# State-space scan, grouped-query attention and two mixture-of-experts blocks

A Trainium2 kernel in raw Bass, and a series of changes to it. Each change is traced through the code, then its result is given.

The kernel builds one list of work items, `p.plan`, in four stages: a scan, a routed feed-forward, attention, and a second routed feed-forward. Each engine walks that list in order and emits only the kinds in its own `work` table. In the attention stage, PE writes scores to banks 0 to 3 and all other products (turns, projections, flips, weighings, outputs) to a `Ring` over banks 4 to 7, and ACT or DVE takes each product out to the arena in SBUF. A product waits in `wait_bank` for the take of the product four places earlier, a taker waits for the ring's `made` count, and `Signal.up` asserts that increments are issued in key order. SP moves the `xa` slots in and out, and a barrier separates the stages.

## The inputs

The reference program's inputs, by name, type and shape:

~~~text
L0_attn_a_x: float32 [8, 512, 512]
L0_attn_a_W_x: float32 [160, 512]
L0_attn_a_W_dt: float32 [512, 128]
L0_attn_a_b_dt: float32 [512]
L0_attn_a_A_log: float32 [512, 16]
L0_attn_a_D_param: float32 [512]
L0_attn_b_Wq: float32 [512, 512]
L0_attn_b_bq: float32 [512]
L0_attn_b_Wk: float32 [128, 512]
L0_attn_b_bk: float32 [128]
L0_attn_b_Wv: float32 [128, 512]
L0_attn_b_bv: float32 [128]
L0_attn_b_Wo: float32 [512, 512]
L0_attn_b_bo: float32 [512]
L0_ffn_gate_w: float32 [64, 512]
L0_ffn_w_gate: float32 [64, 512, 352]
L0_ffn_w_up: float32 [64, 512, 352]
L0_ffn_w_down: float32 [64, 352, 512]
L0_ffn_sw_gate: float32 [512, 704]
L0_ffn_sw_up: float32 [512, 704]
L0_ffn_sw_down: float32 [704, 512]
~~~

## The kernel

This version passes the check below. Parts that the changes do not touch are left out, as marked.

~~~python
from contextlib import ExitStack
import numpy as np
import concourse.bass as bass
from concourse import mybir
FP32 = mybir.dt.float32
BF16 = mybir.dt.bfloat16
I32 = mybir.dt.int32
ALU = mybir.AluOpType
ACT = mybir.ActivationFunctionType
AXIS_X = mybir.AxisListType.X
P = 128
BATCH, SEQ, H = 8, 512, 512
T = BATCH * SEQ
NT = T // P
QT = SEQ // P
HC = H // P
NSTATE, DT_RANK = 16, 128
HEADS, KV_HEADS, HEAD = 16, 4, 32
KV = KV_HEADS * HEAD
REP = HEADS // KV_HEADS
E, TOPK, INTER, CAP = 64, 6, 352, 64
SHARED = 2 * INTER
PAIR = 2 * CAP
NPAIR = E // 2
ROW = H + E
PICKS = CAP // 8
LAST_PICK = 2 * PICKS - 2
NQP = BATCH // 2
EPS = 1e-5
NEG = -1e30
SCALE = float(1.0 / np.sqrt(np.float32(HEAD)))
BANK = 512
ARENA = 52928
NG = 2
Y_BANKS, DA_BANKS, S_BANKS = (0, 1), (2, 3, 4), [5, 6, 7]
GROUPS = NSTATE // NG
STEPS = GROUPS * HC
NSTEP = BATCH * STEPS
HB = 4
NBC = 3
SC = (SHARED + P - 1) // P
LAST_S = SHARED - (SC - 1) * P
OUT = 3
IC = 3
LAST_I = INTER - 2 * P
COLS = P * QT * (QT + 1) // 2
OFFSET = [P * t * (t + 1) // 2 for t in range(QT)]
TURNED_AT = [sum((QT - i) * P for i in range(j)) for j in range(QT)]
FLIPS = ((0,), (1,), (2, 3))
NXA, NSC = 3, 6
DIRECT = (6, 5)
RING_W, RING_X, RING_Y = (5, 4), (3, 2), (4, 2)
BESIDE_SCAN = 7
class Signal:
    def __init__(self, prog, name, keys, by=1, shared=False):
        self.shared = shared
        self.sem = prog.ctx.enter_context(prog.nc.semaphore(name))
        self.name, self.by, self.keys, self.sent = name, by, list(keys), 0
        self.value = {k: (i + 1) * by for i, k in enumerate(self.keys)}
        assert len(self.value) == len(self.keys), name
        prog.signals.append(self)
    def up(self, *key):
        assert self.shared or self.keys[self.sent:self.sent + 1] == [key], (self.name, key, self.sent)
        self.sent += 1
        return self.sem, self.by
class Ring:
    def __init__(self, prog, name, banks, products, takes):
        self.banks, self.products = banks, products
        self.index = {k: i for i, k in enumerate(products)}
        self.made = Signal(prog, name + "_made", products)
        self.taker = {k: e for k, e in takes}
        self.taken_by = {e: Signal(prog, f"{name}_taken_{e}", [k for k, by in takes if by == e])
                         for e in ("act", "dve")}
    def bank(self, *key):
        return self.banks[self.index[key] % len(self.banks)]
    def taken(self, *key):
        return self.taken_by[self.taker[key]]
    def before(self, *key):
        i = self.index[key] - len(self.banks)
        return self.products[i] if i >= 0 else None
class Queue:
    def __init__(self, engine):
        self.engine, self.past = engine, {}
    def wait_ge(self, signal, *key):
        value = signal.value[key]
        if self.past.get(signal.name, 0) < value:
            self.past[signal.name] = value
            self.engine.wait_ge(signal.sem, value)
    def wait_bank(self, ring, *key):
        before = ring.before(*key)
        if before is not None:
            self.wait_ge(ring.taken(*before), *before)
class Arena:
    def __init__(self, base):
        self.base, self.at = base, 0
# ... lines 96 to 110 left out
def over(ap, axis, n):
    v = ap.unsqueeze(axis)
    shape = list(v.shape)
    shape[axis] = n
    return v.to_broadcast(shape)
def step_of(k):
    b, i = divmod(k, STEPS)
    pair, i = divmod(i, 2 * GROUPS)
    g, c = divmod(i, 2)
    return b, 2 * pair + c, g
def step_at(b, c, g):
    return b * STEPS + (c // 2 * GROUPS + g) * 2 + c % 2
def halves(tile, h):
    return tile[:, h * (HC // 2):(h + 1) * (HC // 2), :]
# ... lines 125 to 170 left out
    def run_units():
        for q in range(BESIDE_SCAN):
            while q not in ready:
                yield []
            yield from shared_units(0, [q])
    def is_begun(piece):
        return bool(piece) and piece[-1][0] not in ("hid", "so")
# ... lines 178 to 230 left out
def rest_plan(m, fronted, done, early):
# ... lines 232 to 241 left out
    def quad_of(unit):
        return [i for i in unit if i[0] != "fetch"][0][2]
    def spend(n):
        out = []
        while n > 0 and units and quad_of(units[-1]) in ready:
            out += units.pop()
            n -= 1
        return out
    def front(q):
        for step in front_steps(m, q):
            yield step
        ready.add(q)
        if q + 2 < BATCH:
            yield [("xt_in", m, q + 2)]
# ... lines 256 to 281 left out
    for p in range(NPAIR + 1):
        if p < NPAIR:
            plan += [("up", m, p)]
            plan += [("w_up", m, e + nw) for e in (2 * p, 2 * p + 1) if e + nw < E]
        if p > 0:
            plan += [("down", m, p - 1)]
            plan += [("w_down", m, e + nw) for e in (2 * p - 2, 2 * p - 1) if e + nw < E]
            plan += [("give", m, p - 1, 0)]
        if p < NPAIR:
            plan += [("flip", m, p)]
            if p + 1 < NPAIR:
                plan += [("xturn", m, p + 1)]
            plan += spend(len(units) - left * (NPAIR - 1 - p) // NPAIR)
            if p + 1 + nx < NPAIR:
                plan += [("gather", m, p + 1 + nx)]
        if p > 0:
            plan += [("give", m, p - 1, 1)]
    assert not units
    return plan
def project_steps(b):
    a = ("A", b)
    yield [("stats", a)], []
    yield [("rstd", a)], []
    yield [("apply", a), ("bias", b)], []
    yield [], []
    yield [], []
    for c in range(HC):
        yield [("turn", a, c)], [("turned", a, c)]
    for r in range(REP + 1):
        yield [("proj", b, r)], [("projected", b, r)]
    yield [("values", b)], [("valued", b)]
def out_steps(b):
    for t in range(QT):
        yield [("wo", b, t)], [("x3", b, t)]
def attention_plan():
    plan = [("xa_in", 0), ("attn_w",), ("xa_in", 1)]
    for makes, takes in project_steps(0):
        plan += makes + takes
    nsteps, lag = BATCH * REP * QT, 5
    coming, outs, pending = iter(()), iter(()), []
    for k in range(nsteps + lag + 2 + QT):
        m = k - lag
        flips = [(m // QT, m % QT, j) for j in (0, 2, 1)] if 0 <= m < nsteps else []
        if k < nsteps:
            plan += [("score", k)]
            b = k // (REP * QT)
            if k % (REP * QT) == 0 and b + 1 < BATCH:
                coming = project_steps(b + 1)
            if k % (REP * QT) == 12 and b + 2 < BATCH:
                plan += [("xa_in", b + 2)]
        plan += [i for i in pending if i[0] == "turned"]
        weighs = [m // QT - 1] if m > 0 and m % QT == 0 and m <= nsteps else []
        plan += [("weigh", n) for n in weighs] + [("pflip", *f) for f in flips]
        for c in range(KV_HEADS):
            if k < nsteps:
                plan += [("mask", k, c)]
            if c == 0:
                plan += [("weighed", n) for n in weighs]
            if flips and c < 2:
                plan += [("pcopy", *flips[c])]
        if 0 < k <= nsteps:
            plan += [("divide", k - 1)]
        plan += [i for i in pending if i[0] != "turned"]
        if flips:
            plan += [("pcopy", *flips[2])]
        pending = []
        if weighs and weighs[0] % REP == REP - 1:
            outs = out_steps(weighs[0] // REP)
        for steps in (coming, outs):
            makes, takes = next(steps, ([], []))
            plan += makes
            pending += takes
    assert not pending
    return plan
class Program:
    def __init__(self, nc, ctx, dram):
        self.nc, self.ctx, self.d = nc, ctx, dram
        self.signals = []
        base = ctx.enter_context(nc.sbuf_tensor("arena", [P, ARENA], FP32))
        self.bank = [ctx.enter_context(nc.psum_tensor(f"bank{i}", [P, BANK], FP32)) for i in range(8)]
        scan, done = scan_plan()
        first = rest_plan(0, BESIDE_SCAN, done, (1, 0, 1))
        second = rest_plan(1, 0, [], (3, 3, 1))
        stages = [scan, first, attention_plan(), second]
        self.plan = [("constants",)]
        for i, stage in enumerate(stages):
            self.plan += stage + [("barrier", i)]
        self.memory(Arena(base))
        self.semaphores(stages)
    def memory(self, sb):
        self.ident, self.half = sb.cut([P]), sb.cut([8])
        start = sb.at
        self.x_of, self.norm_of = {}, {}
        self.feed_forward(sb, 0, 8)
        self.turned = [sb.cut([HC, BANK]) for _ in range(2)]
        self.ff_xnT = [{q: self.turned[q % 2] for q in range(BESIDE_SCAN)}, {}]
        after = sb.at
        self.scan_memory(sb)
# ... lines 380 to 389 left out
    def norm_work(self, sb):
        return sb.cut([QT, 6]), sb.cut([QT, 2]), sb.cut([QT]), sb.cut([QT])
# ... lines 392 to 428 left out
        def weights():
            return sb.cut([HC, INTER]), sb.cut([HC, INTER]), sb.cut([IC, H])
# ... lines 431 to 448 left out
    def attention_memory(self, sb):
# ... lines 450 to 453 left out
        self.rope, self.amask = sb.cut([SEQ]), sb.cut([SEQ])
        self.xa = [sb.cut([QT, H]) for _ in range(NXA)]
        self.a_xn, self.a_xnT = sb.cut([QT, H]), sb.cut([HC, SEQ])
        self.qT = [sb.cut([REP, SEQ]) for _ in range(2)]
        self.kT = [sb.cut([SEQ]) for _ in range(2)]
        self.vv = [sb.cut([QT, KV]) for _ in range(2)]
        self.sc = [sb.cut([SEQ]) for _ in range(NSC)]
        self.pr = [sb.cut([KV_HEADS, COLS]) for _ in range(2)]
        self.prT = sb.cut([KV_HEADS, COLS])
        self.nb, self.den, self.rden = (sb.cut([2, KV_HEADS]) for _ in range(3))
        self.yT = sb.cut([REP, SEQ])
        self.a_work = self.norm_work(sb)
    def keys(self, *kinds, parts=None):
        found = [i[1:] for i in self.plan if i[0] in kinds]
        return found if parts is None else [(*k, p) for k in found for p in parts]
    def counter(self, name, *kinds, parts=None, by=1, where=None):
        keys = self.keys(*kinds, parts=parts)
        return Signal(self, name, [k for k in keys if where is None or where(*k)], by)
    def semaphores(self, stages):
        sig = self.counter
        made_by = {"turn": "turn", "bc": "bc", "dtr": "dtr", "dt": "dt", "gate": "gate", "sg": "sg", "su": "su",
                   "sd": "sd", "fold": "fold", "merge": "merge", "lists": "lists", "xturn": "xturn", "down": "down", "proj": "proj",
                   "values": "values", "pflip": "pflip", "weigh": "weigh", "wo": "wo"}
        taken_by = {"turned": ("turn", "act"), "bc_out": ("bc", "act"), "dtr_out": ("dtr", "act"),
                    "dt_out": ("dt", "act"), "logit": ("gate", "act"), "silu": ("sg", "act"), "hid": ("su", "dve"),
                    "so": ("sd", "dve"), "fold": ("fold", "dve"), "merge": ("merge", "dve"), "lists": ("lists", "dve"),
                    "xturn": ("xturn", "dve"),
                    "projected": ("proj", "dve"), "valued": ("values", "dve"), "weighed": ("weigh", "act"),
                    "x3": ("wo", "dve")}
        banks = (S_BANKS, [0, 4, 5, 6, 7], [4, 5, 6, 7], [0, 4, 5, 6, 7])
        self.rings = []
        for i, stage in enumerate(stages):
            products, takes = [], []
            for kind, *key in stage:
                if kind in made_by:
                    products.append((made_by[kind], *key))
                if kind in taken_by:
                    takes.append(((taken_by[kind][0], *key), taken_by[kind][1]))
                elif kind == "pcopy":
                    takes.append((("pflip", *key), "dve" if key[2] == 1 else "act"))
                elif kind == "give" and key[2]:
                    takes.append((("down", *key[:2]), "act"))
            self.rings.append(Ring(self, f"ring{i}", banks[i], products, takes))
        self.stage_done = Signal(self, "stage_done", [(i, n) for i in range(4) for n in range(5)], shared=True)
        self.consts_set = Signal(self, "consts_set", [(i,) for i in range(2)])
        self.summed_up = sig("stats_made", "stats")
        self.varied = sig("varied", "stats")
        self.lifted = sig("var_lifted", "rstd")
        self.rooted = sig("rooted", "rstd", where=lambda n: self.applier(n) == "act")
        self.rstd_made = sig("rstd_made", "rstd")
        norms = [n for n, in self.keys("apply")]
        self.normed_by = {e: Signal(self, "normed_" + e, [(n,) for n in norms if self.applier(n) == e])
                          for e in ("act", "dve", "pool")}
        self.x_in = [sig(f"x_in{s}", "x_in", by=16, where=lambda b, s=s: b % 2 == s) for s in range(2)]
        self.scan_w = sig("scan_w", "scan_w", parts=range(4), by=16)
        self.decay_exp, self.decay_set = sig("decay_exp", "decay_w"), sig("decay_set", "decay_w")
        self.bc_stored = sig("bc_stored", "bc_out", by=16)
        self.soft_exp, self.soft_ln = sig("soft_exp", "soft_exp"), sig("soft_ln", "soft_ln")
        self.dt_ready, self.dtx_ready = sig("dt_ready", "dt_sum"), sig("dtx_ready", "dtx")
# ... lines 513 to 535 left out
        self.route_set = sig("route_set", "route_w", parts=range(2))
        self.pads_out = sig("pads_out", "pads", parts=range(2), by=16)
        steps = ("max", "less", "inv", "score", "top", "six", "marked", "mask")
        self.routed = Signal(self, "routed", [(m, q, s) for m, q in self.keys("route0") for s in steps])
        self.score_exp = sig("score_exp", "route0")
        self.score_out = [sig(f"score_out{s}", "route1", by=16, where=lambda m, q, s=s: q % 2 == s) for s in range(2)]
        self.picked = sig("picked", "fold", "merge", parts=range(LAST_PICK + 1))
        self.slotted = sig("slotted", "merge", parts=range(2))
        self.flip_bank = sig("flip_bank", "lists")
        self.xe_in = [sig(f"xe_in{s}", "gather", by=16, where=lambda m, p, s=s: p % RING_X[m] == s) for s in range(3)]
        self.up_in = [sig(f"up_in{r}", "w_up", parts=range(2), by=16,
                          where=lambda m, e, i, r=r: e % RING_W[m] == r) for r in range(5)]
        self.down_in = [sig(f"down_in{r}", "w_down", parts=range(2), by=16,
                            where=lambda m, e, i, r=r: e % RING_W[m] == r) for r in range(5)]
        self.gate_made, self.up_made = sig("gate_made", "up"), sig("up_made", "up")
        self.gated, self.hidden = sig("gated", "up"), sig("hidden", "up")
        self.flipped, self.hid_turned = sig("flipped", "flip"), sig("hid_turned", "flip")
        self.scaled = sig("scaled", "give", where=lambda m, k, half: half == 0)
        self.xa_in = [sig(f"xa_in{s}", "xa_in", by=16, where=lambda b, s=s: b % NXA == s) for s in range(NXA)]
        self.attn_w = sig("attn_w", "attn_w", parts=range(9), by=16)
        self.amask_set = sig("amask_set", "attn_w", parts=range(2))
        self.biased = sig("biased", "bias")
        self.scored = sig("scored", "score", parts=range(KV_HEADS))
        self.masked, self.exped = sig("masked", "mask"), sig("exped", "mask")
        self.inverted, self.divided = sig("inverted", "divide"), sig("divided", "divide")
        self.x3_stored = [sig(f"x3_stored{s}", "x3", by=16, where=lambda b, t, s=s: t == QT - 1 and b % NXA == s)
                          for s in range(NXA)]
    def norm(self, n):
        if n[0] == "S":
            return self.xin[n[1] % 2], self.s_xn, self.s_work
        if n[0] == "A":
            return self.xa[n[1] % NXA], self.a_xn, self.a_work
        _, m, q = n
        if m == 0 and q < BESIDE_SCAN:
            return self.xin[q % 2], self.s_xn, self.ff[0]["work"]
        return self.ff[m]["xt"][q % 2], self.ff[m]["xn"], self.ff[m]["work"]
    def applier(self, n):
        if n[0] == "A":
            return "pool"
        return "act" if n[0] == "S" or n[0] == "F" and n[1] == 0 and n[2] < BESIDE_SCAN else "dve"
    def normed(self, n):
        return self.normed_by[self.applier(n)]
    def ring_of(self, n):
        if n[0] == "S" or n[0] == "F" and n[1] == 0 and n[2] < BESIDE_SCAN:
            return self.rings[0]
        return self.rings[2 if n[0] == "A" else 1 if n[1] == 0 else 3]
    def turned_to(self, n, c):
        if n[0] == "S":
            return self.s_xnT[n[1] % 2][:, c, :]
        if n[0] == "A":
            return self.a_xnT[:, c, :]
        return self.ff_xnT[n[1]][n[2]][:, c, :]
    def ring_with(self, *key):
        return next(r for r in self.rings if key in r.index)
    def da_bank(self, k, n):
        return DA_BANKS[(k * NG + n) % len(DA_BANKS)]
    def norm_before(self, n):
        mine = [k for k, in self.keys("apply") if self.norm(k)[1] is self.norm(n)[1]]
        i = mine.index(n)
        return mine[i - 1] if i else None
def tensor_engine(p, eng):
    nc, bank, PE = p.nc, p.bank, Queue(eng)
    def constants():
        PE.wait_ge(p.consts_set, 1)
    def barrier(i):
        eng.drain().then_inc(*p.stage_done.up(i, 0))
        PE.wait_ge(p.stage_done, i, 4)
# ... lines 603 to 622 left out
    def bc(b):
        project(b, ("bc", b), slice(DT_RANK, DT_RANK + 2 * NSTATE), 2 * NSTATE)
    def dtr(b):
        project(b, ("dtr", b), slice(0, DT_RANK), DT_RANK)
    def dt(b, c):
        ring = p.rings[0]
        PE.wait_bank(ring, "dt", b, c)
        PE.wait_ge(ring.taken_by["act"], "dtr", b)
        nc.tensor.matmul(bank[ring.bank("dt", b, c)][:, :], p.wdt[:, c * P:(c + 1) * P], p.dtr,
                         start=True, stop=True).then_inc(*ring.made.up("dt", b, c))
    def y_sum(k):
# ... lines 634 to 643 left out
        for n, by in enumerate(("pool", "dve")):
            PE.wait_ge(p.weighted[by], k)
            for t in range(QT):
                i = nc.tensor.matmul(y[:, t * P:(t + 1) * P], w[:, n, t * P:(t + 1) * P], p.ident, is_transpose=True,
# ... lines 648 to 662 left out
    def shared_gate(m, q, j):
# ... lines 664 to 666 left out
        PE.wait_ge(p.shared_w, m, 3)
        PE.wait_ge(turned.taken_by["act"], "turn", ("F", m, q), HC - 1)
        PE.wait_bank(ring, "sg", m, q, j)
        out = bank[ring.bank("sg", m, q, j)]
# ... lines 671 to 706 left out
    def fold(m, i):
        ring, f = p.rings[1 + 2 * m], p.ff[m]
        out = bank[ring.bank("fold", m, i)]
        PE.wait_bank(ring, "fold", m, i)
        PE.wait_ge(p.routed, m, 2 * i + 1, "mask")
        for h in range(2):
            for t in range(QT):
# ... lines 714 to 716 left out
    def merge(m):
        ring, f = p.rings[1 + 2 * m], p.ff[m]
        PE.wait_bank(ring, "merge", m)
        PE.wait_ge(p.picked, m, NQP - 1, LAST_PICK)
        nc.tensor.matmul(bank[ring.bank("merge", m)][0:E, 0:NQP * CAP], p.ident[:, E:2 * E], f["list"][:, 0:NQP * CAP],
                         start=True, stop=True).then_inc(*ring.made.up("merge", m))
# ... lines 723 to 779 left out
    def attn_project(b, r):
        ring = p.rings[2]
        out = bank[ring.bank("proj", b, r)]
        PE.wait_bank(ring, "proj", b, r)
        PE.wait_ge(p.attn_w, 8)
        PE.wait_ge(ring.taken_by["act"], "turn", ("A", b), HC - 1)
        for c in range(HC):
            w = p.wq[:, c, r * P:(r + 1) * P] if r < REP else p.wk[:, c, :]
            i = nc.tensor.matmul(out[:, :], w, p.a_xnT[:, c, :], start=c == 0, stop=c == HC - 1)
        i.then_inc(*ring.made.up("proj", b, r))
    def attn_values(b):
        ring = p.rings[2]
        out = bank[ring.bank("values", b)]
        PE.wait_bank(ring, "values", b)
        for t in range(QT):
            for c in range(HC):
                i = nc.tensor.matmul(out[:, t * P:(t + 1) * P], p.a_xnT[:, c, t * P:(t + 1) * P], p.wv[:, c, :],
                                     start=c == 0, stop=c == HC - 1)
        i.then_inc(*ring.made.up("values", b))
    def score(k):
        n, t = k // QT, QT - 1 - k % QT
        b, r = divmod(n, REP)
        width = (t + 1) * P
        PE.wait_ge(p.rings[2].taken_by["dve"], "values", b)
        if k > 0:
            PE.wait_ge(p.masked, k - 1, KV_HEADS - 1)
        for c in range(KV_HEADS):
            rows = slice(c * HEAD, (c + 1) * HEAD)
            nc.tensor.matmul(bank[c][:, 0:width], p.qT[b % 2][rows, r, t * P:(t + 1) * P],
                             p.kT[b % 2][rows, 0:width], start=True, stop=True).then_inc(*p.scored.up(k, c))
    def probs_flip(n, c, j):
        ring = p.rings[2]
        out = bank[ring.bank("pflip", n, c, j)]
        PE.wait_bank(ring, "pflip", n, c, j)
        PE.wait_ge(p.divided, n * QT + QT - 1)
        width = 0
        for kb in FLIPS[j]:
            for t in range(kb, QT):
                own = p.pr[n % 2][:, c, OFFSET[t] + kb * P:OFFSET[t] + (kb + 1) * P]
                i = nc.tensor.transpose(out[:, width:width + P], own, p.ident)
                width += P
        i.then_inc(*ring.made.up("pflip", n, c, j))
    def weigh(n):
        ring, b = p.rings[2], n // REP
        out = bank[ring.bank("weigh", n)]
        PE.wait_bank(ring, "weigh", n)
        PE.wait_ge(ring.taken_by["act"], "pflip", n, KV_HEADS - 1, 2)
        PE.wait_ge(ring.taken_by["dve"], "pflip", n, KV_HEADS - 1, 1)
        for j in range(QT):
            for c in range(KV_HEADS):
                i = nc.tensor.matmul(out[c * HEAD:(c + 1) * HEAD, j * P:SEQ], p.vv[b % 2][:, j, c * HEAD:(c + 1) * HEAD],
                                     p.prT[:, c, TURNED_AT[j]:TURNED_AT[j] + (QT - j) * P],
                                     start=j == 0, stop=j == QT - 1)
        i.then_inc(*ring.made.up("weigh", n))
    def attn_out(b, t):
        ring = p.rings[2]
        out = bank[ring.bank("wo", b, t)]
        PE.wait_ge(ring.taken_by["act"], "weigh", b * REP + REP - 1)
        PE.wait_bank(ring, "wo", b, t)
        for r in range(REP):
            i = nc.tensor.matmul(out[:, :], p.yT[:, r, t * P:(t + 1) * P], p.wo[:, r, :],
                                 start=r == 0, stop=r == REP - 1)
        i.then_inc(*ring.made.up("wo", b, t))
    work = {"constants": constants, "barrier": barrier, "turn": turn, "bc": bc, "dtr": dtr, "dt": dt, "sum": y_sum,
            "gate": gate, "sg": shared_gate, "su": shared_up, "sd": shared_down, "fold": fold, "merge": merge,
# ... lines 845 to 849 left out
def vector_engine(p, eng):
    nc, bank, V = p.nc, p.bank, Queue(eng)
    def constants():
        V.wait_ge(p.consts_set, 1)
    def barrier(i):
        eng.drain().then_inc(*p.stage_done.up(i, 1))
        V.wait_ge(p.stage_done, i, 4)
    def stats(n):
# ... lines 858 to 860 left out
        elif n[0] == "A":
            V.wait_ge(p.xa_in[n[1] % NXA], n[1])
        elif n[1] == 0 and n[2] < BESIDE_SCAN:
            V.wait_ge(p.x1_added, n[2], HC - 1)
# ... lines 865 to 888 left out
    def decay_w():
        V.wait_ge(p.decay_exp)
        nc.vector.tensor_scalar(p.alog, p.alog, -1.0, None, ALU.mult)
        for c in range(HC):
            i = nc.vector.tensor_scalar(p.diag[:, c, :], p.ident, p.par[:, c, 1:2], None, ALU.mult)
        i.then_inc(*p.decay_set.up())
    def dt_sum(b, h):
        V.wait_ge(p.soft_ln, b, h)
        dt, soft = halves(p.dt[b % 2], h), halves(p.dtx[b % 2], h)
        nc.vector.tensor_tensor(out=dt, in0=dt, in1=soft, op=ALU.add).then_inc(*p.dt_ready.up(b, h))
# ... lines 899 to 911 left out
    def x1(b, c):
        x = p.xin[b % 2][:, :, c * P:(c + 1) * P]
        V.wait_ge(p.y_summed, step_at(b, c, GROUPS - 1))
        nc.vector.tensor_tensor(out=x, in0=x,
                                in1=bank[Y_BANKS[c % 2]][:, :].rearrange("p (t d) -> p t d", t=QT),
                                op=ALU.add).then_inc(*p.x1_added.up(b, c))
# ... lines 918 to 956 left out
    def route1(m, q):
# ... lines 958 to 979 left out
        nc.vector.tensor_scalar(f["mask"][s], marked[:, :, 0:E], -2.0, None,
                                ALU.is_equal).then_inc(*p.routed.up(m, q, "mask"))
    def pick(key, code, out):
        for r in range(PICKS):
# ... lines 984 to 1031 left out
    def expert_hidden(m, k):
# ... lines 1033 to 1037 left out
        nc.vector.tensor_tensor(out=f["hid"], in0=f["sg"], in1=bank[2][:, 0:INTER],
                                op=ALU.mult).then_inc(*p.hidden.up(m, k))
    def attn_w():
        V.wait_ge(p.amask_set, 1)
    def projected(b, r):
        ring = p.rings[2]
        V.wait_ge(ring.made, "proj", b, r)
        V.wait_ge(p.attn_w, 8)
        if b >= 2:
            V.wait_ge(ring.made, "weigh", (b - 1) * REP - 1)
        nc.vector.scalar_tensor_tensor(out=p.qT[b % 2][:, r, :] if r < REP else p.kT[b % 2],
                                       in0=bank[ring.bank("proj", b, r)][:, :],
                                       scalar=p.bq[:, r:r + 1] if r < REP else p.bk[:, 0:1], in1=p.rope,
                                       op0=ALU.add, op1=ALU.mult).then_inc(*ring.taken_by["dve"].up("proj", b, r))
    def valued(b):
        ring = p.rings[2]
        V.wait_ge(ring.made, "values", b)
        nc.vector.tensor_tensor(out=p.vv[b % 2],
                                in0=bank[ring.bank("values", b)][:, :].rearrange("p (t k) -> p t k", t=QT),
                                in1=over(p.bv, 1, QT), op=ALU.add).then_inc(*ring.taken_by["dve"].up("values", b))
    def masked(k, c):
        width = (QT - k % QT) * P
        i = k * KV_HEADS + c
        V.wait_ge(p.scored, k, c)
        if i >= NSC:
            V.wait_ge(p.exped, *divmod(i - NSC, KV_HEADS))
        nc.vector.tensor_tensor_reduce(out=p.sc[i % NSC][:, 0:width], in0=bank[c][:, 0:width],
                                       in1=p.amask[:, SEQ - width:], scale=-SCALE, scalar=3e38, op0=ALU.add,
                                       op1=ALU.min,
                                       accum_out=p.nb[:, k % 2, c:c + 1]).then_inc(*p.masked.up(k, c))
    def divide(k):
        V.wait_ge(p.exped, k, KV_HEADS - 1)
        if k >= 2:
            V.wait_ge(p.divided, k - 2)
        nc.vector.reciprocal(p.rden[:, k % 2, :], p.den[:, k % 2, :]).then_inc(*p.inverted.up(k))
    def probs_flipped(n, c, j):
        if j != 1:
            return
        ring = p.rings[2]
        V.wait_ge(ring.made, "pflip", n, c, j)
        if n > 0:
            V.wait_ge(ring.made, "weigh", n - 1)
        first, width = TURNED_AT[1], (QT - 1) * P
        nc.vector.tensor_copy(p.prT[:, c, first:first + width],
                              bank[ring.bank("pflip", n, c, j)][:, 0:width]).then_inc(
                                  *ring.taken_by["dve"].up("pflip", n, c, j))
    def x3(b, t):
        ring, x = p.rings[2], p.xa[b % NXA]
        V.wait_ge(p.biased, b)
        V.wait_ge(ring.made, "wo", b, t)
        nc.vector.tensor_tensor(out=x[:, t, :], in0=x[:, t, :], in1=bank[ring.bank("wo", b, t)][:, :],
                                op=ALU.add).then_inc(*ring.taken_by["dve"].up("wo", b, t))
    work = {"constants": constants, "barrier": barrier, "stats": stats, "apply": apply, "decay_w": decay_w,
            "dt_sum": dt_sum, "scan": scan, "x1": x1, "hid": hidden, "so": shared_out,
# ... lines 1092 to 1097 left out
def scalar_engine(p, eng):
    nc, bank, A = p.nc, p.bank, Queue(eng)
    def constants():
        A.wait_ge(p.consts_set, 1)
    def barrier(i):
        eng.drain().then_inc(*p.stage_done.up(i, 2))
        A.wait_ge(p.stage_done, i, 4)
    def apply(n):
# ... lines 1106 to 1117 left out
        i.then_inc(*p.normed(n).up(n))
    def turned(n, c):
        ring = p.ring_of(n)
        A.wait_ge(ring.made, "turn", n, c)
# ... lines 1122 to 1125 left out
        if n[0] == "A" and n[1] > 0:
            A.wait_ge(ring.made, "values", n[1] - 1)
        nc.scalar.copy(p.turned_to(n, c), bank[ring.bank("turn", n, c)][:, :]).then_inc(
            *ring.taken_by["act"].up("turn", n, c))
# ... lines 1130 to 1136 left out
    def dtr_out(b):
        ring = p.rings[0]
        A.wait_ge(ring.made, "dtr", b)
        if b > 0:
            A.wait_ge(ring.made, "dt", b - 1, HC - 1)
        nc.scalar.copy(p.dtr, bank[ring.bank("dtr", b)][:, :]).then_inc(*ring.taken_by["act"].up("dtr", b))
# ... lines 1143 to 1152 left out
    def soft_exp(b, h):
        soft = halves(p.dtx[b % 2], h)
        A.wait_ge(p.rings[0].taken_by["act"], "dt", b, HC - 1)
        nc.scalar.activation(soft, soft, ACT.Exp, scale=-1.0).then_inc(*p.soft_exp.up(b, h))
    def soft_ln(b, h):
        soft = halves(p.dtx[b % 2], h)
        A.wait_ge(p.soft_exp, b, 1)
        nc.scalar.activation(soft, soft, ACT.Ln, bias=1.0).then_inc(*p.soft_ln.up(b, h))
    def decay_w():
        A.wait_ge(p.scan_w, 3)
        nc.scalar.activation(p.alog, p.alog, ACT.Exp).then_inc(*p.decay_exp.up())
# ... lines 1164 to 1202 left out
    def expert_gate(m, k):
        f = p.ff[m]
        A.wait_ge(p.gate_made, m, k)
        if k > 0:
            A.wait_ge(p.hidden, m, k - 1)
        nc.scalar.activation(f["sg"], bank[1][:, 0:INTER], ACT.Silu).then_inc(*p.gated.up(m, k))
    def flipped(m, k):
        f = p.ff[m]
        A.wait_ge(p.flipped, m, k)
        if k >= 2:
            A.wait_ge(p.rings[1 + 2 * m].made, "down", m, k - 2)
        nc.scalar.copy(f["hT"][k % 2], bank[3][:, 0:IC * PAIR].rearrange(
            "p (j t) -> p j t", j=IC)).then_inc(*p.hid_turned.up(m, k))
    def give(m, k, half):
        ring, f, ny = p.rings[1 + 2 * m], p.ff[m], RING_Y[m]
        e, mine = 2 * k + half, slice(half * CAP, (half + 1) * CAP)
        A.wait_ge(ring.made, "down", m, k)
        if e >= ny:
            A.wait_ge(p.added, ("give", m, *divmod(e - ny, 2)))
        i = nc.scalar.activation(f["ye"][e % ny][0:CAP, :], bank[ring.bank("down", m, k)][mine, :], ACT.Copy,
                                 scale=f["wts"][mine, k:k + 1])
        if half:
            i.then_inc(*ring.taken_by["act"].up("down", m, k))
        else:
            i.then_inc(*p.scaled.up(m, k, half))
    def exped(k, c):
        n, t = k // QT, QT - 1 - k % QT
        width, i = (t + 1) * P, k * KV_HEADS + c
        A.wait_ge(p.masked, k, c)
        if n >= 2:
            A.wait_ge(p.rings[2].made, "pflip", n - 2, c, 1)
        if k >= 2:
            A.wait_ge(p.divided, k - 2)
        nc.scalar.activation(p.pr[n % 2][:, c, OFFSET[t]:OFFSET[t] + width], p.sc[i % NSC][:, 0:width], ACT.Exp,
                             scale=-1.0, bias=p.nb[:, k % 2, c:c + 1],
                             accum_out=p.den[:, k % 2, c:c + 1]).then_inc(*p.exped.up(k, c))
    def probs_flipped(n, c, j):
        if j == 1:
            return
        ring = p.rings[2]
        A.wait_ge(ring.made, "pflip", n, c, j)
        if n > 0:
            A.wait_ge(ring.made, "weigh", n - 1)
        first, width = TURNED_AT[FLIPS[j][0]], sum((QT - kb) * P for kb in FLIPS[j])
        nc.scalar.copy(p.prT[:, c, first:first + width], bank[ring.bank("pflip", n, c, j)][:, 0:width]).then_inc(
            *ring.taken_by["act"].up("pflip", n, c, j))
    def weighed(n):
        ring = p.rings[2]
        A.wait_ge(ring.made, "weigh", n)
        if n >= REP:
            A.wait_ge(ring.made, "wo", n // REP - 1, QT - 1)
        nc.scalar.copy(p.yT[:, n % REP, :], bank[ring.bank("weigh", n)][:, :]).then_inc(
            *ring.taken_by["act"].up("weigh", n))
    work = {"constants": constants, "barrier": barrier, "apply": apply, "turned": turned, "bc_out": bc_out, "dtr_out": dtr_out,
            "dt_out": dt_out, "soft_exp": soft_exp, "soft_ln": soft_ln, "decay_w": decay_w, "scan": decay,
            "logit": logit, "silu": silu, "route0": route0, "up": expert_gate, "flip": flipped, "give": give,
            "mask": exped, "pcopy": probs_flipped, "weighed": weighed}
    for kind, *key in p.plan:
        if kind in work:
            work[kind](*key)
def pool_engine(p, eng):
    nc, G = p.nc, Queue(eng)
    def constants():
        nc.gpsimd.memset(p.half, -0.5)
        nc.gpsimd.memset(p.ident, 0.0).then_inc(*p.consts_set.up(0))
        G.wait_ge(p.consts_set, 0)
        nc.gpsimd.affine_select(out=p.ident, in_=p.ident, compare_op=ALU.not_equal, fill=1.0, base=0,
                                pattern=[[-1, P]], channel_multiplier=1).then_inc(*p.consts_set.up(1))
        G.wait_ge(p.consts_set, 1)
    def barrier(i):
        if p.adds and i in (1, 3):
            mine = [k for k in p.adds if k[1] == i // 2]
            G.wait_ge(p.added, mine[-1])
        eng.drain().then_inc(*p.stage_done.up(i, 3))
        G.wait_ge(p.stage_done, i, 4)
    def rstd(n):
        _, _, (_, mv, out, shift) = p.norm(n)
        G.wait_ge(p.varied, n)
# ... lines 1281 to 1302 left out
    def dtx(b, h):
        s = b % 2
        G.wait_ge(p.dt_ready, b, h)
        nc.gpsimd.tensor_tensor(out=halves(p.dtx[s], h), in0=halves(p.dt[s], h), in1=halves(p.s_xnT[s], h),
                                op=ALU.mult).then_inc(*p.dtx_ready.up(b, h))
# ... lines 1308 to 1315 left out
    def weigh_c(k):
        h = p.hb[k % HB][:, 0, :]
        G.wait_ge(p.scanned, k, 0)
        nc.gpsimd.tensor_tensor(out=h, in0=h, in1=p.bc[k // 2 % NBC][:, 1, 0, :], op=ALU.mult).then_inc(
            *p.weighted["pool"].up(k))
# ... lines 1321 to 1370 left out
    def give(m, k, half):
# ... lines 1372 to 1376 left out
        add_rows(("give", m, k, half), m, f["ye"][e % RING_Y[m]][0:CAP, :], f["tok1"][0:CAP, e:e + 1])
    def attn_w():
        nc.gpsimd.memset(p.amask, 0.0).then_inc(*p.amask_set.up(0))
        G.wait_ge(p.amask_set, 0)
        nc.gpsimd.affine_select(out=p.amask[:, SEQ - P:], in_=p.amask[:, SEQ - P:], compare_op=ALU.is_ge, fill=NEG,
                                base=0, pattern=[[-1, P]], channel_multiplier=1).then_inc(*p.amask_set.up(1))
    def bias(b):
        x = p.xa[b % NXA]
        G.wait_ge(p.normed(("A", b)), ("A", b))
        G.wait_ge(p.attn_w, 8)
        nc.gpsimd.tensor_tensor(out=x, in0=x, in1=over(p.bo, 1, QT), op=ALU.add).then_inc(*p.biased.up(b))
    def divide(k):
# ... lines 1389 to 1400 left out
def sync_engine(p, eng):
# ... lines 1402 to 1409 left out
    def tokens(view, b):
        return view[:, b * QT:(b + 1) * QT, :]
    def constants():
        SP.wait_ge(p.consts_set, 1)
    def barrier(i):
# ... lines 1415 to 1428 left out
        if i == 2:
            for b in range(BATCH - NXA, BATCH):
                SP.wait_ge(p.x3_stored[b % NXA], b, QT - 1)
        eng.drain().then_inc(*p.stage_done.up(i, 4))
        SP.wait_ge(p.stage_done, i, 4)
# ... lines 1434 to 1442 left out
    def scan_w():
        nc.sync.dma_start(p.wx, d["wxT"].rearrange("(c p) k -> p c k", p=P)).then_inc(*p.scan_w.up(0))
        nc.sync.dma_start(p.wdt, d["wdtT"]).then_inc(*p.scan_w.up(1))
        nc.sync.dma_start(p.par, d["par"]).then_inc(*p.scan_w.up(2))
        nc.sync.dma_start(p.alog, d["A_log"].rearrange("(c p) n -> p c n", p=P)).then_inc(*p.scan_w.up(3))
# ... lines 1448 to 1455 left out
    def bc_out(b):
        SP.wait_ge(p.rings[0].taken_by["act"], "bc", b)
        nc.sync.dma_start(d["bc"][b, :, :], p.bcs[0:2 * NSTATE, :]).then_inc(*p.bc_stored.up(b))
    def bc_in(n):
        b, g = n // (2 * GROUPS), n % GROUPS
        SP.wait_ge(p.bc_stored, b)
        if n >= NBC:
            k = (n - NBC) * 2 + 1
            SP.wait_ge(p.fed, k)
            SP.wait_ge(p.weighted["pool"], k)
            SP.wait_ge(p.weighted["dve"], k)
        states = d["bc"][b].rearrange("(w n) t -> w n t", w=2)[:, g * NG:(g + 1) * NG, :]
        nc.sync.dma_start(p.bc[n % NBC], states.partition_broadcast(P)).then_inc(*p.bc_in[n % NBC].up(n))
    def x1(b, c):
        if c == HC - 1:
            SP.wait_ge(p.x1_added, b, c)
            nc.sync.dma_start(tokens(x1_v, b), p.xin[b % 2]).then_inc(*p.x1_stored[b % 2].up(b, c))
# ... lines 1473 to 1482 left out
    def fetch(m, q, t):
# ... lines 1484 to 1489 left out
        if i >= OUT:
            SP.wait_ge(p.so_stored[s], m, *divmod(i - OUT, QT))
        nc.sync.dma_start(p.ff[m]["so"][s], d["x3" if m else "x1"][i * P:(i + 1) * P, :]).then_inc(
            *p.so_in[s].up(m, q, t))
    def so(m, q, t):
# ... lines 1495 to 1507 left out
    def pads(m):
        f = p.ff[m]
        SP.wait_ge(p.route_set, m, 1)
        nc.sync.dma_start(d["xn"][T:T + CAP, :], f["zero"][0:CAP, :]).then_inc(*p.pads_out.up(m, 0))
        nc.sync.dma_start(d["out" if m else "y"][T:T + CAP, :], f["zero"][0:CAP, 0:H]).then_inc(*p.pads_out.up(m, 1))
# ... lines 1513 to 1529 left out
    def route1(m, q):
        SP.wait_ge(p.routed, m, q, "score")
        nc.sync.dma_start(tokens(score_v, q), p.ff[m]["score"][q % 2][:, :, 0:E]).then_inc(*p.score_out[q % 2].up(m, q))
    def turnover(m):
# ... lines 1534 to 1538 left out
        if DIRECT[m] < BATCH:
            SP.wait_ge(p.y_copied, m, BATCH - 1)
    def xa_in(b):
        if b >= NXA:
            SP.wait_ge(p.x3_stored[b % NXA], b - NXA, QT - 1)
        nc.sync.dma_start(p.xa[b % NXA], tokens(y_v[0], b)).then_inc(*p.xa_in[b % NXA].up(b))
    def attn_w():
        blocks = "(c p) n -> p c n"
        nc.sync.dma_start(p.wq, d["wqT"].rearrange(blocks, p=P)).then_inc(*p.attn_w.up(0))
        nc.sync.dma_start(p.wk, d["wkT"].rearrange(blocks, p=P)).then_inc(*p.attn_w.up(1))
        nc.sync.dma_start(p.wv, d["wvT"].rearrange(blocks, p=P)).then_inc(*p.attn_w.up(2))
        nc.sync.dma_start(p.wo, d["woT"].rearrange(blocks, p=P)).then_inc(*p.attn_w.up(3))
        nc.sync.dma_start(p.bq, d["bq"]).then_inc(*p.attn_w.up(4))
        nc.sync.dma_start(p.bk, d["bk"]).then_inc(*p.attn_w.up(5))
        nc.sync.dma_start(p.bv, d["bv"].partition_broadcast(P)).then_inc(*p.attn_w.up(6))
        nc.sync.dma_start(p.bo, d["bo"].partition_broadcast(P)).then_inc(*p.attn_w.up(7))
        nc.sync.dma_start(p.rope, d["rope"]).then_inc(*p.attn_w.up(8))
    def x3(b, t):
        if t == QT - 1:
            SP.wait_ge(p.rings[2].taken_by["dve"], "wo", b, t)
            nc.sync.dma_start(tokens(x3_v, b), p.xa[b % NXA]).then_inc(*p.x3_stored[b % NXA].up(b, t))
    work = {"constants": constants, "barrier": barrier, "x_in": x_in, "scan_w": scan_w, "ff_w": ff_w,
            "bc_out": bc_out, "bc_in": bc_in, "x1": x1, "xn_out": xn_out, "fetch": fetch, "so": so, "xt_in": xt_in,
# ... lines 1562 to 1571 left out
        def _(eng):
            tensor_engine(p, eng)
        @block.vector
        def _(eng):
            vector_engine(p, eng)
        @block.scalar
        def _(eng):
            scalar_engine(p, eng)
        @block.gpsimd
        def _(eng):
            pool_engine(p, eng)
        @block.sync
        def _(eng):
            sync_engine(p, eng)
        for s in p.signals:
            assert s.sent == len(s.keys), (s.name, s.sent, len(s.keys))
def rope_factor():
    f = np.float32
    inv = f(10000.0) ** (f(-2.0) * np.arange(HEAD // 2, dtype=f) / f(HEAD))
    theta = np.arange(SEQ, dtype=f)[:, None] * inv[None, :]
    both = (np.cos(theta) + np.sin(theta)).astype(f)
    return np.ascontiguousarray(np.tile(np.concatenate([both, both], axis=1).T, (P // HEAD, 1)))
# ... lines 1594 to 1611 left out
SCRATCH = {"bc": (BATCH, 2 * NSTATE, SEQ), "x1": (T, H), "x3": (T, H),
           "y": (T + CAP, H), "xn": (T + CAP, ROW)}
def declare(nc, arrays):
    dram = {n: nc.dram_tensor(f"in_{n}", a.shape, FP32, kind="ExternalInput").ap() for n, a in arrays.items()}
    for n, shape in SCRATCH.items():
        dram[n] = nc.dram_tensor(f"scratch_{n}", shape, FP32).ap()
    dram["out"] = nc.dram_tensor("out", (T + CAP, H), FP32, kind="ExternalOutput").ap()
    build(nc, dram)
# ... lines 1620 to 1628 left out
~~~

## The check

Each version is built for the chip and then run in the instruction-level simulator with its race detector on. The run must end, and the outputs must be finite and agree with the reference within bounds. A version can fail by a data race (a PSUM bank conflict among them), a semaphore race, a deadlock, NaN or inf, wrong values, a read of memory that it has not written, or a refusal by the build. The simulator fills memory that was never written with NaN and refuses most reads of bytes that still belong to an earlier tile.

## Change 1, to the kernel above

~~~diff
--- before.py
+++ after.py
@@ -303,8 +303,6 @@
     yield [("stats", a)], []
     yield [("rstd", a)], []
     yield [("apply", a), ("bias", b)], []
-    yield [], []
-    yield [], []
     for c in range(HC):
         yield [("turn", a, c)], [("turned", a, c)]
     for r in range(REP + 1):
@@ -314,7 +312,7 @@
     for t in range(QT):
         yield [("wo", b, t)], [("x3", b, t)]
 def attention_plan():
-    plan = [("xa_in", 0), ("attn_w",), ("xa_in", 1)]
+    plan = [("xa_in", 0), ("attn_w",)]
     for makes, takes in project_steps(0):
         plan += makes + takes
     nsteps, lag = BATCH * REP * QT, 5
@@ -325,10 +323,9 @@
         if k < nsteps:
             plan += [("score", k)]
             b = k // (REP * QT)
-            if k % (REP * QT) == 0 and b + 1 < BATCH:
+            if k % (REP * QT) == 1 and b + 1 < BATCH:
+                plan += [("xa_in", b + 1)]
                 coming = project_steps(b + 1)
-            if k % (REP * QT) == 12 and b + 2 < BATCH:
-                plan += [("xa_in", b + 2)]
         plan += [i for i in pending if i[0] == "turned"]
         weighs = [m // QT - 1] if m > 0 and m % QT == 0 and m <= nsteps else []
         plan += [("weigh", n) for n in weighs] + [("pflip", *f) for f in flips]
~~~

The two idle steps of `project_steps` go, the next batch's steps start at position 1 of sixteen, and each `xa_in` comes right before them. Two things are to be checked: whether every `pflip` whose bank last held a `proj` or `wo` product can wait for DVE's take without a cycle, and whether `xa_in` reloads an `xa` slot only after its `x3_stored` count.

`("proj", 1, 0)` is ring product 26, made at k = 8. k = 9 makes `("weigh", 0)` as 27 and flips 0, 2, 1 as 28, 29, 30, so 30 waits for DVE's take of 26. At k = 24 `("proj", 2, 0)` and `("wo", 0, 3)` are 91 and 92, and at k = 25 flips 2 and 1 are 95 and 96, waiting for both. DVE meets `projected(2, 0)` and `x3(0, 3)` after its four `masked` and `divide(24)`, but before its own `pcopy`. The scores of 25 precede the flips on PE. `masked(25, 2)`, `masked(25, 3)` and `divide(24)` need no `exped` later than step 24, and `projected(2, 0)` needs weigh 3, made at k = 21. Nothing there needs a copy from iteration 25, so no cycle forms.

`xa_in(b + 1)` stands at k = 16b + 1 and waits for `x3_stored` of batch b - 2. That store is issued at 16(b - 1) + 9, eight iterations earlier on the same SP list. For batch 3 the wait is the first 16 counts of slot 0, which is a complete DMA.

Verdict: it passes the check.

Result: the version passed the check.

## Change 2, on top of change 1

~~~diff
--- before.py
+++ after.py
@@ -317,39 +317,38 @@
         plan += makes + takes
     nsteps, lag = BATCH * REP * QT, 5
     coming, outs, pending = iter(()), iter(()), []
-    for k in range(nsteps + lag + 2 + QT):
-        m = k - lag
-        flips = [(m // QT, m % QT, j) for j in (0, 2, 1)] if 0 <= m < nsteps else []
+    for k in range(nsteps + lag + 2 + QT + 1):
         if k < nsteps:
             plan += [("score", k)]
             b = k // (REP * QT)
             if k % (REP * QT) == 1 and b + 1 < BATCH:
                 plan += [("xa_in", b + 1)]
                 coming = project_steps(b + 1)
-        plan += [i for i in pending if i[0] == "turned"]
-        weighs = [m // QT - 1] if m > 0 and m % QT == 0 and m <= nsteps else []
-        plan += [("weigh", n) for n in weighs] + [("pflip", *f) for f in flips]
-        for c in range(KV_HEADS):
-            if k < nsteps:
-                plan += [("mask", k, c)]
-            if c == 0:
-                plan += [("weighed", n) for n in weighs]
-            if flips and c < 2:
-                plan += [("pcopy", *flips[c])]
+        plan += [i for i in pending if by_act(i)]
+        if k < nsteps:
+            plan += [("mask", k, c) for c in range(KV_HEADS)]
         if 0 < k <= nsteps:
             plan += [("divide", k - 1)]
-        plan += [i for i in pending if i[0] != "turned"]
-        if flips:
-            plan += [("pcopy", *flips[2])]
+        plan += [i for i in pending if not by_act(i)]
         pending = []
-        if weighs and weighs[0] % REP == REP - 1:
-            outs = out_steps(weighs[0] // REP)
+        m = k - lag
+        if m > 0 and m % QT == 0 and m <= nsteps:
+            n = m // QT - 1
+            plan += [("weigh", n)]
+            pending += [("weighed", n)]
+            if n % REP == REP - 1:
+                outs = out_steps(n // REP)
+        if 0 <= m < nsteps:
+            plan += [("pflip", m // QT, m % QT, j) for j in (0, 2, 1)]
+            pending += [("pcopy", m // QT, m % QT, j) for j in (0, 2, 1)]
         for steps in (coming, outs):
             makes, takes = next(steps, ([], []))
             plan += makes
             pending += takes
     assert not pending
     return plan
+def by_act(item):
+    return item[0] in ("turned", "weighed") or item[0] == "pcopy" and item[3] != 1
 class Program:
     def __init__(self, nc, ctx, dram):
         self.nc, self.ctx, self.d = nc, ctx, dram
~~~

Each iteration's `weigh` and `pflip` items move to its end, in that order, and `weighed` and all `pcopy` items join `pending` for the next iteration. Two things are to be checked: whether every `wait_bank` of `weigh` and `pflip` names a product whose take can run first, and whether ACT and DVE issue their takes in the order of the `taken_by` keys.

`weigh` and the three flips are the first ring products of an iteration, at most four, so four places back always lies in an earlier iteration. Products of k - 1 are taken in k ahead of these items: ACT's before `mask`, DVE's after `divide`. At k = 9 `("weigh", 0)` is 27 and waits for 23, `("pflip", 0, 3, 0)`; flips 28, 29, 30 wait for 24, 25 and 26, the last being `("proj", 1, 0)`.

ACT's `exped(8, 3)` waits for `pflip` (0, 3, 1) at the end of its own iteration. DVE's takes and the items ahead of them there need no `exped` later than step 7, so PE gets there. A fifth product, 31, waits for 27, and `weighed(0)` opens ACT's iteration 10 without needing `score(10)`.

`pending` holds `weighed`, `pcopy` 0, 2, 1, then the step takes. Filtering by `by_act` keeps that order: ACT gets 0 and 2, DVE gets 1. The `takes` list is read from the same plan that both engines walk, so each `up` meets its key.

Verdict: it passes the check.

Result: the version passed the check.

## Change 3, to the kernel above

~~~diff
--- before.py
+++ after.py
@@ -478,8 +478,8 @@
                     "dt_out": ("dt", "act"), "logit": ("gate", "act"), "silu": ("sg", "act"), "hid": ("su", "dve"),
                     "so": ("sd", "dve"), "fold": ("fold", "dve"), "merge": ("merge", "dve"), "lists": ("lists", "dve"),
                     "xturn": ("xturn", "dve"),
-                    "projected": ("proj", "dve"), "valued": ("values", "dve"), "weighed": ("weigh", "act"),
-                    "x3": ("wo", "dve")}
+                    "projected": ("proj", "dve"), "valued": ("values", "dve"), "weigh": ("weigh", "act"),
+                    "wo": ("wo", "dve")}
         banks = (S_BANKS, [0, 4, 5, 6, 7], [4, 5, 6, 7], [0, 4, 5, 6, 7])
         self.rings = []
         for i, stage in enumerate(stages):
~~~

The ring's take lists are now keyed on the plan items `weigh` and `wo` instead of `weighed` and `x3`; the engines' work tables stay. Two things are to be checked: whether DVE's takes of `wo` keep their order against `projected`, `valued` and `pcopy` as `Signal.up` asserts, and whether no ACT take lies in the plan between a `weigh` and its `weighed`.

`wo` items close the iterations at k % 16 of 5 to 8, and each `x3` follows in the next iteration's pending takes. `project_steps` starts at position 0 with three norm steps and two empty ones, so it yields turns at 5 to 8, `proj` at 9 to 13 and `values` at 14. Any step take pending beside an `x3` is therefore `turned`, which belongs to ACT. Between `wo` and `x3` also lie masks, `pcopy` of 0 and 2, and `divide`; DVE's own `pcopy` comes after the pending takes. No `projected`, `valued` or DVE `pcopy` lies between, so the key moved to `wo` keeps its rank in DVE's list.

Between `weigh` and `weighed` the plan holds at most three `pflip`, which ACT's `work` does not list, and `mask` of head 0, which is no take. `turned` stands before `weigh`, and ACT's first `pcopy` stands after `weighed`. ACT's list therefore also keeps its order. Each `up` finds the key it asserts, the `taker` of each product is the same engine, and every wait has the same count.

Verdict: it passes the check.

Result: the version passed the check.

## Change 4, on top of change 2

~~~diff
--- before.py
+++ after.py
@@ -332,19 +332,19 @@
         plan += [i for i in pending if not by_act(i)]
         pending = []
         m = k - lag
+        if 0 <= m < nsteps:
+            plan += [("pflip", m // QT, m % QT, j) for j in range(3)]
+            pending += [("pcopy", m // QT, m % QT, j) for j in range(3)]
+        for steps in (coming, outs):
+            makes, takes = next(steps, ([], []))
+            plan += makes
+            pending += takes
         if m > 0 and m % QT == 0 and m <= nsteps:
             n = m // QT - 1
             plan += [("weigh", n)]
             pending += [("weighed", n)]
             if n % REP == REP - 1:
                 outs = out_steps(n // REP)
-        if 0 <= m < nsteps:
-            plan += [("pflip", m // QT, m % QT, j) for j in (0, 2, 1)]
-            pending += [("pcopy", m // QT, m % QT, j) for j in (0, 2, 1)]
-        for steps in (coming, outs):
-            makes, takes = next(steps, ([], []))
-            plan += makes
-            pending += takes
     assert not pending
     return plan
 def by_act(item):
@@ -1226,7 +1226,7 @@
         width, i = (t + 1) * P, k * KV_HEADS + c
         A.wait_ge(p.masked, k, c)
         if n >= 2:
-            A.wait_ge(p.rings[2].made, "pflip", n - 2, c, 1)
+            A.wait_ge(p.rings[2].made, "pflip", n - 2, c, 2)
         if k >= 2:
             A.wait_ge(p.divided, k - 2)
         nc.scalar.activation(p.pr[n % 2][:, c, OFFSET[t]:OFFSET[t] + width], p.sc[i % NSC][:, 0:width], ACT.Exp,
~~~

`pflip` and `pcopy` items now run in order 0, 1, 2, `weigh` moves behind them and the step products, and `exped` waits for `pflip` 2. Two things are to be checked: whether the bank `weigh` waits for is freed by a take that does not itself wait for that `weigh`, and whether `pflip` 2 is the last made of its three before `exped` overwrites `pr`.

An iteration now makes `pflip` 0, 1, 2, then the step products, then `weigh`. Counting from zero, k = 8 makes flips 23 to 25 and `("proj", 1, 0)` as 26. k = 9 makes `("pflip", 1, 0, 0)` as 27, then 28 and 29, `("proj", 1, 1)` as 30 and `("weigh", 0)` as 31. Products 31 and 27 share bank 7, so `wait_bank` in `weigh(0)` waits for ACT's take of 27.

That take is `pcopy` (1, 0, 0), ACT's first item of k = 10. Its `probs_flipped` has n = 1 and waits for `made` of `("weigh", 0)`, count 32, before it copies. PE waits for the copy, and the copy waits for PE. PE never issues `score(10)`, so DVE's `masked(10, 0)` waits for a score, and the `reciprocal` that Pool's `divide(9)` needs stays behind it.

The other place holds: with order 0, 1, 2 the count of flip 2 covers all three. For `exped(8, 3)` that is product 25, whose bank ACT freed by copying 21 before its masks. The circle at `weigh(0)` stops every engine.

Verdict: it deadlocks.

Result: the version deadlocked.

~~~text
DeadlockException: Deadlock detected!
simulate(): machine quiescent with 59 timeline(s) still parked — deadlock:
  core 0 I-14257: parked on SemWait { wait: SyncWait { sync_type: semaphore, id: 192, ant_name: Some("scored"), wait_mode: sem_ge_imm, wait_value: Some(41), wait_reg: None }, receive_overhead_ns: 7 }
  core 0 I-14259: parked on DeviceAcquire { device: Engine { engine: DVE, component: WAIT_STAGE }, role: OTHER, parts: DeviceParts { mask: 65535, mode: 0 } }
  core 0 I-14261: parked on DeviceAcquire { device: Engine { engine: DVE, component: WAIT_STAGE }, role: OTHER, parts: DeviceParts { mask: 65535, mode: 0 } }
  core 0 I-19314: parked on SemWait { wait: SyncWait { sync_type: semaphore, id: 106, ant_name: Some("ring2_made"), wait_mode: sem_ge_imm, wait_value: Some(32), wait_reg: None }, receive_overhead_ns: 8 }
[cut]
~~~

## Change 5, to the kernel above

~~~diff
--- before.py
+++ after.py
@@ -1256,7 +1256,7 @@
     work = {"constants": constants, "barrier": barrier, "apply": apply, "turned": turned, "bc_out": bc_out, "dtr_out": dtr_out,
             "dt_out": dt_out, "soft_exp": soft_exp, "soft_ln": soft_ln, "decay_w": decay_w, "scan": decay,
             "logit": logit, "silu": silu, "route0": route0, "up": expert_gate, "flip": flipped, "give": give,
-            "mask": exped, "pcopy": probs_flipped, "weighed": weighed}
+            "mask": exped, "pflip": probs_flipped, "weigh": weighed}
     for kind, *key in p.plan:
         if kind in work:
             work[kind](*key)
~~~

The scalar engine now runs `probs_flipped` and `weighed` at the plan items `pflip` and `weigh` rather than at `pcopy` and `weighed`. Two things are to be checked: whether ACT, waiting for both flips before its `exped` calls, holds up nothing that PE or DVE needs to make those flips, and whether its takes still follow the key order of `taken_by["act"]`.

In iteration k ACT now meets `turned`, `weighed` and the copies of flips 0 and 2, and only then its four `exped`. PE issues `score(k)` before `weigh` and the flips. DVE's `masked(k, c)` needs the `exped` six tiles back, none later than (k - 1, 1), and `divide(k - 1)` needs `exped(k - 1, 3)`. ACT has all of those behind it, so DVE needs nothing that ACT withholds.

The banks agree. At k = 9 `("weigh", 0)` and flip 0 are products 26 and 27, reusing 22 and 23, which ACT copied in k = 8; flip 2 is 28 and reuses 24, DVE's copy of k = 8. At k = 25 flip 2 is 94 and reuses 90, a turn that `turned` takes ahead of the wait.

The keys of `taken_by["act"]` come per iteration as `turned`, `weighed`, `pcopy` 0, `pcopy` 2. ACT's calls come at `turned`, `weigh`, `pflip` 0, `pflip` 2, and `if j == 1:` returns for the third. Each `up` meets its key, and the wait for weigh `n - 1` still guards `prT`.

Verdict: it passes the check.

Result: the version passed the check.

## Change 6, on top of change 2

~~~diff
--- before.py
+++ after.py
@@ -1226,7 +1226,7 @@
         width, i = (t + 1) * P, k * KV_HEADS + c
         A.wait_ge(p.masked, k, c)
         if n >= 2:
-            A.wait_ge(p.rings[2].made, "pflip", n - 2, c, 1)
+            A.wait_ge(p.rings[2].made, "pflip", n - 2, c, 2)
         if k >= 2:
             A.wait_ge(p.divided, k - 2)
         nc.scalar.activation(p.pr[n % 2][:, c, OFFSET[t]:OFFSET[t] + width], p.sc[i % NSC][:, 0:width], ACT.Exp,
~~~

`exped` now waits for `pflip` index 2 of row `n - 2` instead of index 1 before it writes `pr`. Two things are to be checked: whether the `made` value of that key covers every transpose reading the part of `pr` overwritten, given the plan's order `(0, 2, 1)`, and whether PE can reach that `pflip` while ACT waits in the same iteration.

`exped(8, 3)` has n = 2 and t = 3, and writes columns 768 to 1279 of head 3 in `p.pr[0]`. The flips of row 0, head 3, read that slot at the end of k = 8 in the order 0, 2, 1, as ring products 23, 24, 25. The wait on index 2 is met at count 25, before `("pflip", 0, 3, 1)` is made. That flip's transpose with kb = 1, t = 3 reads columns 896 to 1023, inside the range being written.

No other wait orders the pair. `masked(8, 3)` follows a score that PE issued before these flips, and `divided` 6 is older. Product 25 is also held until DVE takes 21, behind `masked(8, 3)`. Heads 0 to 2 are covered: their flips precede `score(8)`, and the Trainium skill's page "TensorE: Matmul & The Clock Gate" states that matmuls complete in program order.

PE does reach flip 2, since 24 reuses 20, which ACT copies before its masks. The wait therefore ends early, and row 2's exponentials race row 0's probabilities, on a chip as well.

Verdict: it fails with a data race.

Result: the version failed with a data race.

~~~text
RaceCondition: Single-core race (core 0)
READ(arena) without proper synchronization with prior op WRITE(arena) which is Activation instruction #1015, but this READ is only synchronized with Activation instructions through #1010.
Prior Instruction I-19280 : ACT Activation wait:S[ring2_made]>=25 out=[dt.float32@arena_set+31000:[[52928, 128], [1, 512]], dt.float32@arena_set+41763:[[52928, 128], [1, 1]]] in=[dt.float32@arena_set+25880:[[52928, 128], [1, 512]], dt.float32@arena_set+41755:[[52928, 128], [1, 1]], -1, 0] func=ActivationFunctionType.Exp  update:S[exped]++1
[cut]
~~~
